# A change to a kernel

A Trainium2 kernel in raw Bass for eight cores. Each change is traced through the code before it is run; then its result is given, and at the end why.

## The inputs

From the reference program:

~~~python
kernel_name = 'mk_rec_standalone_d1_rec_r8_338394'
_drawn_inputs = setup_inputs
def setup_inputs(seed: int=0):
    np.random.seed(seed)
    _w = jnp.asarray
    def _rec_inputs():
        import jax
        import jax.numpy as jnp
        _rk = jax.random.key(seed)
        r_dense_features = -0.000520686 + 1.00062 * jax.random.normal(jax.random.fold_in(_rk, 1), (2048, 512), jnp.float32)
        r_sparse_features = jax.random.randint(jax.random.fold_in(_rk, 2), (26, 2048, 50), 0, 12500, jnp.int32)
        return (r_dense_features, r_sparse_features)
    r_dense_features, r_sparse_features = _rec_inputs()
    def _L0_rec_setup():
        import jax, jax.numpy as jnp
        import numpy as np
        NUM_TABLES = 26
        NUM_EMB = 12500
        EMB_DIM = 64
        DENSE_DIM = 512
        BATCH = 512
        BAG = 50
        HIDDEN_OUT = 512
        def _mlp(x, w1, b1, w2, b2):
            h = jax.nn.relu(x @ w1.T + b1)
            return jax.nn.relu(h @ w2.T + b2)
        key = jax.random.key(seed)
        ks = jax.random.split(key, 12)
        dense_features = jax.random.normal(ks[0], (BATCH, DENSE_DIM), dtype=jnp.float32)
        sparse_features = jax.random.randint(ks[1], (NUM_TABLES, BATCH, BAG), 0, NUM_EMB, dtype=jnp.int64)
        emb_tables = jax.random.normal(ks[2], (NUM_TABLES, NUM_EMB, EMB_DIM), dtype=jnp.float32) * 0.01
        d_w1 = jax.random.normal(ks[3], (DENSE_DIM, DENSE_DIM), dtype=jnp.float32) * (1.0 / np.sqrt(DENSE_DIM))
        d_b1 = jnp.zeros((DENSE_DIM,), dtype=jnp.float32)
        d_w2 = jax.random.normal(ks[4], (EMB_DIM, DENSE_DIM), dtype=jnp.float32) * (1.0 / np.sqrt(DENSE_DIM))
        d_b2 = jnp.zeros((EMB_DIM,), dtype=jnp.float32)
        feat_dim = EMB_DIM * NUM_TABLES + EMB_DIM
        o_w1 = jax.random.normal(ks[5], (HIDDEN_OUT, feat_dim), dtype=jnp.float32) * (1.0 / np.sqrt(feat_dim))
        o_b1 = jnp.zeros((HIDDEN_OUT,), dtype=jnp.float32)
        o_w2 = jax.random.normal(ks[6], (1, HIDDEN_OUT), dtype=jnp.float32) * (1.0 / np.sqrt(HIDDEN_OUT))
        o_b2 = jnp.zeros((1,), dtype=jnp.float32)
        return dict(dense_features=dense_features, sparse_features=sparse_features, emb_tables=emb_tables, d_w1=d_w1, d_b1=d_b1, d_w2=d_w2, d_b2=d_b2, o_w1=o_w1, o_b1=o_b1, o_w2=o_w2, o_b2=o_b2)
    _L0_rec_all = _L0_rec_setup()
    _L0_rec_in = {k: v for k, v in _L0_rec_all.items() if k in ('emb_tables', 'd_w1', 'd_b1', 'd_w2', 'd_b2', 'o_w1', 'o_b1', 'o_w2', 'o_b2')}
    del _L0_rec_all
    return {'r_dense_features': r_dense_features, 'r_sparse_features': r_sparse_features, 'L0_rec_emb_tables': _L0_rec_in['emb_tables'], 'L0_rec_d_w1': _L0_rec_in['d_w1'], 'L0_rec_d_b1': _L0_rec_in['d_b1'], 'L0_rec_d_w2': _L0_rec_in['d_w2'], 'L0_rec_d_b2': _L0_rec_in['d_b2'], 'L0_rec_o_w1': _L0_rec_in['o_w1'], 'L0_rec_o_b1': _L0_rec_in['o_b1'], 'L0_rec_o_w2': _L0_rec_in['o_w2'], 'L0_rec_o_b2': _L0_rec_in['o_b2']}
def setup_inputs(seed=0):
    import zlib
    import numpy as np
    out = dict(_drawn_inputs(seed))
    spreads = {'L0_rec_d_b1': (0.0, 0.1), 'L0_rec_d_b2': (0.0, 0.1), 'L0_rec_o_b1': (0.0, 0.1)}
    factors = {}
    for name, (base, spread) in spreads.items():
        noise = np.random.default_rng([zlib.crc32(name.encode()), seed]).standard_normal(out[name].shape)
        drawn = base * np.exp(spread * noise) if base else spread * noise
        out[name] = jnp.asarray(drawn.astype(out[name].dtype))
    for name, factor in factors.items():
        out[name] = (out[name] * factor).astype(out[name].dtype)
    return out
~~~

## The kernel

This version passes the check below. Lines that stand in the diff are not repeated here, as marked.

~~~python
from contextlib import ExitStack
import numpy as np
import concourse.bass as bass
import concourse.mybir as mybir
P = 128
ALU = mybir.AluOpType
ACT = mybir.ActivationFunctionType
AXX = mybir.AxisListType.X
F32 = mybir.dt.float32
F32R = mybir.dt.float32r
BF16 = mybir.dt.bfloat16
U8 = mybir.dt.uint8
U16 = mybir.dt.uint16
I32 = mybir.dt.int32
CORES = 8
NT, NV, D = 26, 12500, 64
ROWS, BAG = 2048, 50
DI, HID = 512, 512
NB = ROWS // CORES
UNITS = NB // P
GATHERED = 4
NS = NT - GATHERED
LOW = -(-NV // P)
NVP = P * LOW
# ... lines 25 to 34 stand in the diff
K1 = IDX_ROWS + 1
ONES = float(np.uint32(0x3F803F80).view(np.float32))
# ... lines 37 to 90 stand in the diff
    def dram(name, shape, dt=F32, kind="ExternalInput"):
        return nc.dram_tensor(name, shape, dt, kind=kind).ap()
    tables = dram("tables", [NT, NVP, D])
    pair_idx = dram("pair_idx", [NS, IDX_ROWS, PAIRS], I32)
    bag_idx_in = dram("bag_idx", [P, GATHERS * BAG], I32)
    dense_t = dram("dense_t", [DI, NB])
    dw1_t = dram("dw1_t", [DI, DI])
    dw2_t = dram("dw2_t", [DI, D])
    db1 = dram("db1", [P, DI // P])
    db2 = dram("db2", [D, 1])
    ow1_first = dram("ow1_first", [D + 1, HID])
    ow1_counted = dram("ow1_counted", [NS, P, HID])
    ow1_gathered = dram("ow1_gathered", [GATHERED * D, HID])
    ow2_in = dram("ow2", [P, HID])
    ob2_in = dram("ob2", [P, 1])
    out = dram("out", [NB, 1], kind="ExternalOutput")
    with ExitStack() as ctx:
        def sb(name, shape, dt):
            return ctx.enter_context(nc.sbuf_tensor(name, shape, dt))
        def sem(name):
# ... lines 111 to 119 stand in the diff
        iota = sb("iota", [P, P, 2], U16)
        ident = sb("ident", [P, P], F32)
        feat_t = sb("feat_t", [P, W_RING, NB], F32)
        w1 = sb("w1", [P, W_RING, HID], F32)
        w_ends = sb("w_ends", [P, HID], F32)
# ... lines 125 to 131 stand in the diff
        ob2 = sb("ob2_sb", [P, 1], F32)
# ... lines 133 to 139 stand in the diff
        tails_set = sem("tails_set")
        last_tail_set = sem("last_tail_set")
        idx_loaded = sem("idx_loaded")
        digits_set = sem("digits_set")
        block_loaded = [sem(f"block_loaded{i}") for i in range(RAWS)]
        block_rounded = sem("block_rounded")
        block_split = sem("block_split")
        low_hot = sem("low_hot")
        high_hot = sem("high_hot")
# ... lines 149 to 155 stand in the diff
        bag_idx_loaded = sem("bag_idx_loaded")
        base_set = sem("base_set")
# ... lines 158 to 164 stand in the diff
        ones_set = sem("ones_set")
        w_loaded = [sem(f"w_loaded{i}") for i in range(W_RING)]
        first_w_loaded = sem("first_w_loaded")
        last_w_loaded = sem("last_w_loaded")
        first_hidden_added = sem("first_hidden_added")
        hidden_added = sem("hidden_added")
        hidden_ready = sem("hidden_ready")
        final_step = sem("final_step")
# ... lines 173 to 198 stand in the diff
                if t >= 1:
                    sp.wait_ge(digits_set, 2 * t)
                sp.dma_start(idx[0:IDX_ROWS, :], pair_idx[t]).then_inc(idx_loaded, 16)
            def load_block(n):
                t, b = divmod(n, BLOCKS)
                if n >= RAWS:
                    sp.wait_ge(block_split, n - RAWS + 1)
                sp.dma_start(raw[:, n % RAWS, :, :],
                             tables[t].rearrange("(p l) d -> p l d", l=LOW)[:, b * BL:(b + 1) * BL, :]) \
                  .then_inc(block_loaded[n % RAWS], 16)
            def load_weights(n):
                if n < W_RING:
                    sp.wait_ge(dense_product, 5)
                else:
                    sp.wait_ge(hidden_added, n - W_RING + 1)
                kind, i = order[n]
                rows = feature_rows(order[n])
                src = ow1_counted[i] if kind == "counted" else ow1_gathered[D * (i // UNITS):D * (i // UNITS + 1), :]
                sp.dma_start(w1[0:rows, n % W_RING, :], src).then_inc(w_loaded[n % W_RING], 16)
            load_idx(0)
            weights = 0
            for n in range(BLOCKS_ALL):
                while weights < len(order) and n >= BLOCKS and \
# ... lines 222 to 234 stand in the diff
            for n in range(weights, len(order)):
                load_weights(n)
            sp.wait_ge(final_step, 2 * UNITS + 1)
            sp.dma_start(out.rearrange("(k p) a -> p (k a)", p=P), y[:, :], allow_slow_non_contiguous=True) \
              .then_inc(y_stored, 16)
            sp.wait_ge(y_stored, 16)
        @block.gpsimd
        def _(pool):
            pool.dma_start(bag_idx[:, :], bag_idx_in).then_inc(bag_idx_loaded, 16)
# ... lines 244 to 250 stand in the diff
            pool.wait_ge(ones_set, 1)
            pool.memset(ident[:, :], 0.0).then_inc(consts_set, 1)
            pool.wait_ge(consts_set, 1)
            pool.affine_select(out=ident[:, :], in_=ident[:, :], compare_op=ALU.not_equal, fill=1.0,
                               base=0, pattern=[[-1, P]], channel_multiplier=1).then_inc(ident_ready, 1)
            pool.wait_ge(ident_ready, 1)
            pool.iota(base.rearrange("p (t n) -> p t n", t=GATHERED), pattern=[[NVP, GATHERED], [0, UNITS * BAG]],
                      base=NS * NVP, channel_multiplier=0).then_inc(base_set, 1)
            pool.wait_ge(base_set, 1)
            pool.wait_ge(bag_idx_loaded, 16)
            pool.tensor_tensor(bag_idx[:, :], bag_idx[:, :], base, ALU.add).then_inc(rows_ready, 1)
# ... lines 262 to 268 stand in the diff
                    pool.wait_ge(group_added, ADDS * g + max(k, 1))
                for n in range(m * GROUP, (m + 1) * GROUP):
                    j = n % GROUP
                    pool.indirect_dma_start(rows_in[:, m % GROUP_RING, j * D:(j + 1) * D], None, all_rows,
                                            bass.IndirectOffsetOnAxis(ap=bag_idx[:, n:n + 1], axis=0)) \
                        .then_inc(group_landed[m % GROUP_RING], 16)
            for i in range(GROUP_RING):
                pool.wait_ge(group_landed[i], 16 * GROUP * len(range(i, GATHERS * GROUPS, GROUP_RING)))
# ... lines 277 to 317 stand in the diff
                if o >= 2:
                    pe.wait_ge(dense_done, o - 1 if o < 4 else 4)
                for b in range(4):
                    if o < 4:
                        last = pe.matmul(hidden[o % 2][:, 0:NB], dw1[:, b, o * P:(o + 1) * P], x_t[:, b, :],
                                         start=(b == 0), stop=(b == 3))
                    else:
                        last = pe.matmul(hidden[0][0:D, 0:NB], dw2[:, b, :], dense_hid[b], start=(b == 0), stop=(b == 3))
# ... lines 326 to 338 stand in the diff
                rows = feature_rows(f)
                cols = slice(k * P, (k + 1) * P) if f[0] == "counted" else slice(0, P)
                if k == 0 or f[0] == "gathered":
                    pe.wait_ge(w_loaded[n % W_RING], 16 * (n // W_RING + 1))
                    if f[0] == "counted":
                        pe.wait_ge(sums_copied, f[1] + 1)
                    else:
                        pe.wait_ge(gathered_copied, f[1] + 1)
                mm = pe.matmul(hidden[k][:, :], feat_t[0:rows, n % W_RING, cols], w1[0:rows, n % W_RING, :],
                               start=False, stop=(n == len(order) - 1))
                if n == len(order) - 1:
                    mm.then_inc(hidden_ready, 1)
                elif k == UNITS - 1 or f[0] == "gathered":
                    mm.then_inc(hidden_added, 1)
            def first_hidden():
                pe.wait_ge(first_w_loaded, 16)
                pe.wait_ge(ones_set, 1)
                pe.wait_ge(dense_done, 5)
                for k in range(UNITS):
                    mm = pe.matmul(hidden[k][:, :], dense_out[:, k * P:(k + 1) * P], w_ends[0:D + 1, :], start=True, stop=False)
                mm.then_inc(first_hidden_added, 1)
            for step in range(STEPS):
                if step < COUNTED_STEPS:
# ... lines 362 to 372 stand in the diff
                        if hidden_step(f, k) == step:
                            add_hidden(f, k)
        @block.scalar
        def _(act):
            act.dma_start(x_t[:, :, :], dense_t.rearrange("(b p) n -> p b n", p=P)).then_inc(dense_loaded, 16)
            act.dma_start(dw1[:, :, :], dw1_t.rearrange("(b p) o -> p b o", p=P)).then_inc(dense_loaded, 16)
            act.dma_start(dw2[:, :, :], dw2_t.rearrange("(b p) o -> p b o", p=P)).then_inc(dense_loaded, 16)
            act.dma_start(b1[:, :], db1).then_inc(dense_loaded, 16)
            act.dma_start(b2[:, :], db2).then_inc(dense_loaded, 16)
            def dense_layer(o):
                act.wait_ge(dense_product, o + 1)
                if o < 4:
                    dst, src, bias = dense_hid[o], hidden[o % 2][:, 0:NB], b1[:, o:o + 1]
                else:
                    dst, src, bias = dense_out[0:D, :], hidden[0][0:D, 0:NB], b2[:, 0:1]
                act.activation(dst, src, ACT.Relu, bias=bias).then_inc(dense_done, 1)
# ... lines 389 to 432 stand in the diff
            copy_sums(NS - 1)
        @block.vector
        def _(dve):
            rows = slice(0, IDX_ROWS)
            def split_high(t):
                dve.wait_ge(idx_loaded, 16 * (t + 1))
                dve.tensor_scalar(high[rows, t % 2, :], idx[rows, :], 1.0 / LOW, -(LOW - 1) / (2 * LOW),
                                  ALU.mult, ALU.add).then_inc(digits_set, 1)
            def split_low(t):
# ... lines 442 to 471 stand in the diff
                dve.wait_ge(block_rounded, n + 1)
                dve.tensor_tensor(planes[:, n % RING, :, 1, :].bitcast(F32R), raw[:, n % RAWS, :, :], planes[:, n % RING, :, 0, :], ALU.subtract) \
                    .then_inc(block_split, 1)
            def add_group(g, k):
                m = GROUPS * g + k
                if k == 1:
                    dve.wait_ge(group_landed[(m - 1) % GROUP_RING], 16 * GROUP * ((m - 1) // GROUP_RING + 1))
                    if g > 0:
                        dve.wait_ge(gathered_summed, g)
                else:
                    dve.wait_ge(group_added, ADDS * g + k - 1)
# ... lines 483 to 525 stand in the diff
            for k in range(UNITS):
                n = 2 * k
                dve.wait_ge(hidden_ready, k + 1)
                dve.scalar_tensor_tensor(weighted[:, k, :], hidden[k][:, :], 0.0, w_ends[:, :], ALU.max, ALU.mult) \
                    .then_inc(final_step, 1)
                dve.wait_ge(final_step, n + 1)
                dve.tensor_reduce(y[:, k:k + 1], weighted[:, k, :], AXX, ALU.add).then_inc(final_step, 1)
            dve.wait_ge(final_step, 2 * UNITS)
            dve.tensor_scalar(y[:, :], y[:, :], ob2[:, 0:1], 0.0, ALU.add, ALU.max).then_inc(final_step, 1)
    return nc
def kernel(r_dense_features, r_sparse_features, L0_rec_emb_tables, L0_rec_d_w1, L0_rec_d_b1, L0_rec_d_w2, L0_rec_d_b2,
           L0_rec_o_w1, L0_rec_o_b1, L0_rec_o_w2, L0_rec_o_b2):
    from concourse.bass_utils import run_bass_kernel_spmd
    def lay(a):
        return np.ascontiguousarray(np.asarray(a))
    dense, sparse = np.asarray(r_dense_features), np.asarray(r_sparse_features)
    tables = np.zeros((NT, NVP, D), np.float32)
    tables[:, :NV] = np.asarray(L0_rec_emb_tables)
    ow1_t = np.asarray(L0_rec_o_w1).T
    shared = {
        "tables": tables,
        "dw1_t": lay(np.asarray(L0_rec_d_w1).T),
        "dw2_t": lay(np.asarray(L0_rec_d_w2).T),
        "db1": lay(np.asarray(L0_rec_d_b1).reshape(DI // P, P).T),
        "db2": lay(np.asarray(L0_rec_d_b2).reshape(D, 1)),
        "ow1_first": lay(np.concatenate([ow1_t[:D], np.asarray(L0_rec_o_b1).reshape(1, HID)])),
        "ow1_counted": lay(np.concatenate([ow1_t[D:D + NS * D].reshape(NS, D, HID)] * PLANES, axis=1)),
        "ow1_gathered": lay(ow1_t[D + NS * D:]),
        "ow2": lay(np.repeat(np.asarray(L0_rec_o_w2).reshape(1, HID), P, axis=0)),
        "ob2": lay(np.repeat(np.asarray(L0_rec_o_b2).reshape(1, 1), P, axis=0)),
    }
# ... lines 557 to 563 stand in the diff
        bag_idx = mine[NS:].reshape(GATHERED, UNITS, P, BAG).transpose(2, 0, 1, 3).reshape(P, GATHERS * BAG)
        maps.append({**shared, "pair_idx": pair_idx, "bag_idx": lay(bag_idx),
                     "dense_t": lay(dense[c * NB:(c + 1) * NB].T)})
    res = run_bass_kernel_spmd(build(), maps, core_ids=list(range(CORES)))
    return np.concatenate([res.results[c]["out"] for c in range(CORES)], axis=0)
~~~

## The check

Each version is built for the chip and then run in the instruction-level simulator with its race detector on. The run must end, and the outputs must be finite and agree with the reference within bounds. A version can fail by a data race, a semaphore race, a deadlock, NaN or inf, wrong values, a read of memory that it has not written, or a refusal by the build. The simulator fills memory that was never written with NaN and refuses most reads of bytes that still belong to an earlier tile.

## Change 1, to the kernel above

~~~diff
--- before.py
+++ after.py
@@ -25,10 +25,8 @@
 BL = 14
 BLOCKS = LOW // BL
 PLANES = 2
-PARTS = 2
-PART_BLOCKS = (4, 3)
-PART_FIRST = (0, PART_BLOCKS[0])
-PART_ROWS = tuple(n * BL for n in PART_BLOCKS)
+ROW_BLOCK = 7
+ROW_BLOCKS = LOW // ROW_BLOCK
 PAIRS = NB // 2
 HALF = 64
 IDX_ROWS = HALF + BAG
@@ -37,54 +35,53 @@
 SHIFTS = float(np.uint32(0x4B004B00).view(np.float32))
 PAD = 1 << 14
 SECOND = 256.0
-QUARTERS = 4
-QPAIRS = PAIRS // QUARTERS
-CP = 16
-STRIDE = 64
-QCHUNKS = QPAIRS // CP
-PCHUNKS = QUARTERS * QCHUNKS
-TCHUNKS = PARTS * PCHUNKS
-ROUNDS = PARTS * QUARTERS
+CP = 8
+CC = 2 * CP
+CHUNKS = PAIRS // CP
+STRIDE = 128
 SLOTS = 2
-HIGHS = 4
-LOWS = 2
+HALF_CHUNKS = 2
+HPAIRS = HALF_CHUNKS * CP
+ROUNDS = CHUNKS // HALF_CHUNKS
+HIGHS = 5
+DENSE_HIGHS = 2
+LOWS = 3
 RAWS = 4
 RING = 4
 LATE = 1
-SPREAD = PCHUNKS - LATE
-ACT_LEAD = 6
-DVE_LEAD = 2
-HIGH_ROUNDS = (-2, 0, 2, 3)
-DENSE_STEPS = (2, 3, 4, 5, 7)
+ACT_LEAD = 5
+DVE_LEAD = 3
+HIGH_LEAD = 1
+DENSE_STEPS = (0, 1, 2, 3, 5)
 GATHERS = GATHERED * UNITS
-GROUP = 10
+GROUP = 5
 GROUPS = BAG // GROUP
-GROUP_RING = 4
-HALVED = GROUP // 2
-DENSE_GROUP = 3
+GROUP_RING = 6
+DENSE_GROUPS = 2
 ADDS = GROUPS - 1
-ADD_ROUNDS = 4
+ADD_ROUNDS = 2
+UNIT_STEPS = CHUNKS // 2
 TURN_STEP = 2
 W_RING = 2
-assert LOW == BLOCKS * BL and sum(PART_BLOCKS) == BLOCKS and NB % P == 0 and 2 * D == P and max(PART_ROWS) <= STRIDE \
-    and BAG % GROUP == 0 and ADDS * ADD_ROUNDS <= ROUNDS * ((NS - 1) // GATHERS)
-COUNTED_STEPS = NS * TCHUNKS
-STEPS = COUNTED_STEPS + PCHUNKS + 1
-def sums_start(g):
-    return PCHUNKS * (g + 1) + LATE
+assert LOW == BLOCKS * BL == ROW_BLOCKS * ROW_BLOCK and NB % P == 0 and 2 * D == P and BL == 2 * ROW_BLOCK \
+    and LOW <= STRIDE and ROW_BLOCKS == CHUNKS - 2 and BAG % GROUP == 0
+GATHERS = GATHERED * UNITS
+COUNTED_STEPS = NS * CHUNKS
+STEPS = COUNTED_STEPS + LATE + ROW_BLOCKS + 1
+def place(k):
+    return (k + ROW_BLOCKS) % CHUNKS
 def block_due(n):
     t, b = divmod(n, BLOCKS)
-    part = 1 if b >= PART_FIRST[1] else 0
-    return sums_start(PARTS * t + part) + SPREAD * (b - PART_FIRST[part]) // PART_BLOCKS[part]
-def gathered_table(g):
-    return -(-(NS - 1) * (g + 1) // GATHERS)
+    return CHUNKS * (t + 1) + LATE + BL // ROW_BLOCK * b
+def unit_step(g):
+    return UNIT_STEPS * (2 * (NS - 1) * (g + 1) // GATHERS)
 def schedule():
     features = {}
     for t in range(NS - 1):
-        features["counted", t] = TCHUNKS * (t + 2)
+        features["counted", t] = CHUNKS * (t + 2)
     features["counted", NS - 1] = STEPS - 1
     for g in range(GATHERS):
-        features["gathered", g] = TCHUNKS * gathered_table(g) + PCHUNKS
+        features["gathered", g] = unit_step(g) + TURN_STEP + 4
     return features, sorted(features, key=features.get)
 def build():
     nc = bass.Bass("TRN2", target_bir_lowering=False)
@@ -111,9 +108,9 @@
             return ctx.enter_context(nc.semaphore(name))
         raw = sb("raw", [P, RAWS, BL, D], F32)
         planes = sb("planes", [P, RING, BL, PLANES, D], F32)
-        counts = [sb(f"counts{i}", [P, PART_ROWS[i], NB], F32) for i in range(PARTS)]
-        hot_high = sb("hot_high", [P, HIGHS, QPAIRS // 2, P, 2], BF16)
-        hot_low = sb("hot_low", [P, LOWS, QPAIRS * max(PART_ROWS)], BF16)
+        counts = sb("counts", [P, CHUNKS, ROW_BLOCK, CHUNKS, CC], F32)
+        hot_high = sb("hot_high", [P, HIGHS, HPAIRS // 2, P, 2], BF16)
+        hot_low = sb("hot_low", [P, LOWS, HPAIRS // 2, LOW, 2], BF16)
         idx = sb("idx", [P, PAIRS], I32)
         high = sb("high", [P, 2, PAIRS], U16)
         low = sb("low", [P, 2, PAIRS], U16)
@@ -125,7 +122,7 @@
         bag_idx = sb("bag_idx_sb", [P, GATHERS * BAG], I32)
         rows_in = sb("rows_in", [P, GROUP_RING, GROUP * D], F32)
         bag_part = sb("bag_part", [P, GROUP * D], F32)
-        base = rows_in[:, 0, 0:GATHERS * BAG].bitcast(I32)
+        base = rows_in[:, :, :].rearrange("p r d -> p (r d)")[:, 0:GATHERS * BAG].bitcast(I32)
         dense_out = sb("dense_out", [D + 1, NB], F32)
         b1 = sb("b1", [P, DI // P], F32)
         b2 = sb("b2", [D, 1], F32)
@@ -133,7 +130,8 @@
         y = sb("y", [P, UNITS], F32)
         slots = ctx.enter_context(nc.psum_tensor("slots", [P, SLOTS, CP * STRIDE], F32))
         hidden = [ctx.enter_context(nc.psum_tensor(f"hidden{k}", [P, 512], F32)) for k in range(UNITS)]
-        acc = [ctx.enter_context(nc.psum_tensor(f"acc{i}", [P, 512], F32)) for i in range(2)]
+        acc = ctx.enter_context(nc.psum_tensor("acc", [P, 512], F32))
+        turned = ctx.enter_context(nc.psum_tensor("turned", [P, 512], F32))
         consts_set = sem("consts_set")
         iota_ready = sem("iota_ready")
         ident_ready = sem("ident_ready")
@@ -149,7 +147,7 @@
         weighted_second = sem("weighted_second")
         slot_filled = sem("slot_filled")
         slot_emptied = sem("slot_emptied")
-        block_summed = sem("block_summed")
+        rows_summed = sem("rows_summed")
         sums_copied = sem("sums_copied")
         gathered_summed = sem("gathered_summed")
         gathered_copied = sem("gathered_copied")
@@ -158,7 +156,6 @@
         rows_ready = sem("rows_ready")
         group_landed = [sem(f"group_landed{i}") for i in range(GROUP_RING)]
         group_added = sem("group_added")
-        bag_halved = sem("bag_halved")
         dense_loaded = sem("dense_loaded")
         dense_product = sem("dense_product")
         dense_done = sem("dense_done")
@@ -173,26 +170,29 @@
         y_stored = sem("y_stored")
         x_t = w1[:, :, :].rearrange("p a o -> p (a o)").rearrange("p (b n) -> p b n", b=4)
         dense_hid = [feat_t[:, 0, :], feat_t[:, 1, :]] + \
-            [rows_in[:, DENSE_GROUP, 0:NB], rows_in[:, DENSE_GROUP, NB:2 * NB]]
+            [rows_in[:, GROUP_RING - 2 + i, 0:NB] for i in range(2)]
         dw2 = w_ends[:, 0:4 * D].rearrange("p (b o) -> p b o", b=4)
-        dw1 = hot_high[:, HIGHS - 1, :, :, :].rearrange("p b c e -> p (b c e)").bitcast(F32).rearrange("p (b o) -> p b o", b=4)
+        dw1 = hot_high[:, HIGHS - DENSE_HIGHS:HIGHS, :, :, :].rearrange("p a b c e -> p (a b c e)").bitcast(F32) \
+            .rearrange("p (b o) -> p b o", b=4)
         weighted = hot_high[:, :, :, :, :].rearrange("p a b c e -> p (a b c e)").bitcast(F32)[:, 0:UNITS * HID] \
             .rearrange("p (k o) -> p k o", k=UNITS)
         block = ctx.enter_context(nc.Block())
         BLOCKS_ALL = NS * BLOCKS
         features, order = schedule()
         place_of = {f: n for n, f in enumerate(order)}
-        def low_slot(r):
-            rows = PART_ROWS[r // QUARTERS % PARTS]
-            return hot_low[:, r % LOWS, 0:QPAIRS * rows].rearrange("p (b l e) -> p b l e", l=rows, e=2)
+        def stored(t, k):
+            if t % 2 == 0:
+                return counts[:, 0:ROW_BLOCKS, :, place(k), :]
+            return counts[:, place(k), :, 0:ROW_BLOCKS, :].rearrange("p r a n -> p a r n")
+        def counted_row(t, a, r):
+            return counts[:, a, r, :, :] if t % 2 == 0 else counts[:, :, r, a, :]
         def feature_rows(f):
             return PLANES * D if f[0] == "counted" else D
         def hidden_step(f, k):
             if f[0] == "gathered":
                 return features[f] if f[1] % UNITS == k else None
             return min(features[f] + k, STEPS - 1)
-        def gathered_bank(g):
-            return acc[gathered_table(g) % 2][0:D, NB:NB + P]
+        gathered_bank = turned[0:D, 0:P]
         @block.sync
         def _(sp):
             def load_idx(t):
@@ -222,13 +222,15 @@
                         (weights < W_RING or features[order[weights - W_RING]] + 2 < block_due(n - RAWS) - DVE_LEAD):
                     load_weights(weights)
                     weights += 1
-                load_block(n)
-                if n % BLOCKS == 1 and n // BLOCKS + 1 < NS:
-                    load_idx(n // BLOCKS + 1)
-                if n == BLOCKS:
+                if n == RAWS:
                     sp.wait_ge(dense_product, 5)
                     sp.dma_start(w_ends[0:D + 1, :], ow1_first).then_inc(first_w_loaded, 16)
                     sp.dma_start(ob2[:, :], ob2_in).then_inc(last_w_loaded, 16)
+                load_block(n)
+                if n == 1:
+                    load_idx(1)
+                if n % BLOCKS == RAWS and n // BLOCKS + 2 < NS:
+                    load_idx(n // BLOCKS + 2)
                 if n == 2 * BLOCKS:
                     sp.wait_ge(first_hidden_added, 1)
                     sp.dma_start(w_ends[:, :], ow2_in).then_inc(last_w_loaded, 16)
@@ -244,7 +246,7 @@
             pool.iota(iota[:, :, :], pattern=[[1, P], [0, 2]], base=0, channel_multiplier=0).then_inc(iota_ready, 1)
             pool.wait_ge(iota_ready, 1)
             tails = hot_high[96:P, :, :, :, :].rearrange("p a b c e -> p a (b c e)").bitcast(F32)
-            for i in range(HIGHS - 1):
+            for i in range(HIGHS - DENSE_HIGHS):
                 pool.memset(tails[:, i, :], ONES).then_inc(tails_set, 1)
                 pool.wait_ge(tails_set, i + 1)
             pool.memset(dense_out[D:D + 1, :], 1.0).then_inc(ones_set, 1)
@@ -262,7 +264,7 @@
             pool.wait_ge(rows_ready, 1)
             all_rows = tables.rearrange("t v d -> (t v) d")
             for m in range(GATHERS * GROUPS):
-                if m == DENSE_GROUP:
+                if m == GROUP_RING - DENSE_GROUPS:
                     pool.wait_ge(dense_done, 5)
                 if m >= GROUP_RING:
                     g, k = divmod(m - GROUP_RING, GROUPS)
@@ -277,41 +279,31 @@
         @block.tensor
         def _(pe):
             def count_chunk(step):
-                t, c = divmod(step, TCHUNKS)
-                part, c = divmod(c, PCHUNKS)
-                q = QUARTERS * t + c // QCHUNKS
-                r = step // QCHUNKS
-                if step % QCHUNKS == 0:
-                    pe.wait_ge(high_hot, q + 1)
+                r = step // HALF_CHUNKS
+                if step % HALF_CHUNKS == 0:
+                    pe.wait_ge(high_hot, r + 1)
                     pe.wait_ge(weighted_second, r + 1)
                 if step >= SLOTS:
                     pe.wait_ge(slot_emptied, step - SLOTS + 1)
                 for i in range(CP):
-                    pair = CP * (step % QCHUNKS) + i
-                    last = pe.matmul(slots[:, step % SLOTS, i * STRIDE:i * STRIDE + PART_ROWS[part]],
-                                     hot_high[0:K1, q % HIGHS, pair // 2, :, pair % 2],
-                                     low_slot(r)[0:K1, pair // 2, :, pair % 2], start=True, stop=True)
+                    pair = CP * (step % HALF_CHUNKS) + i
+                    last = pe.matmul(slots[:, step % SLOTS, i * STRIDE:i * STRIDE + LOW],
+                                     hot_high[0:K1, r % HIGHS, pair // 2, :, pair % 2],
+                                     hot_low[0:K1, r % LOWS, pair // 2, :, pair % 2], start=True, stop=True)
                 last.then_inc(slot_filled, 1)
-            def sum_rows(g, lo, hi):
-                t, part = divmod(g, PARTS)
-                for n in range(lo, hi):
-                    row = PART_FIRST[part] * BL + n
-                    b = BLOCKS * t + row // BL
-                    if n == 0:
-                        pe.wait_ge(slot_emptied, PCHUNKS * (g + 1))
-                    if row == 0 and t >= 2:
-                        pe.wait_ge(sums_copied, t - 1)
-                    if row % BL == 0:
-                        pe.wait_ge(block_split, b + 1)
-                    mm = pe.matmul(acc[t % 2][:, 0:NB], planes[:, b % RING, row % BL, :, :].rearrange("p s d -> p (s d)").bitcast(F32R),
-                                   counts[part][:, n, :].bitcast(F32R), start=(row == 0), stop=(row == LOW - 1))
-                    if row % BL == BL - 1:
-                        mm.then_inc(block_summed, 1)
-            def sums_at(step):
-                g, i = divmod(step - LATE, PCHUNKS)
-                if 1 <= g <= PARTS * NS and i < SPREAD:
-                    rows = PART_ROWS[(g - 1) % PARTS]
-                    sum_rows(g - 1, rows * i // SPREAD, rows * (i + 1) // SPREAD)
+            def sum_rows(t, a):
+                if a == 0:
+                    pe.wait_ge(slot_emptied, CHUNKS * (t + 1))
+                    if t >= 1:
+                        pe.wait_ge(sums_copied, t)
+                n = BLOCKS * t + a * ROW_BLOCK // BL
+                if a * ROW_BLOCK % BL == 0:
+                    pe.wait_ge(block_split, n + 1)
+                for r in range(ROW_BLOCK):
+                    row = a * ROW_BLOCK + r
+                    mm = pe.matmul(acc[:, 0:NB], planes[:, n % RING, row % BL, :, :].rearrange("p s d -> p (s d)").bitcast(F32R),
+                                   counted_row(t, a, r).bitcast(F32R), start=(row == 0), stop=(row == LOW - 1))
+                mm.then_inc(rows_summed, 1)
             def dense_product_of(o):
                 if o == 0:
                     pe.wait_ge(dense_loaded, 16 * 5)
@@ -326,13 +318,12 @@
                 last.then_inc(dense_product, 1)
             def turn_gathered(g):
                 pe.wait_ge(ident_ready, 1)
-                pe.wait_ge(bag_halved, g + 1)
-                pe.wait_ge(sums_copied, gathered_table(g) - 1)
+                pe.wait_ge(group_added, ADDS * (g + 1))
                 if g > 0:
                     pe.wait_ge(gathered_copied, g)
-                for j in range(HALVED):
-                    mm = pe.matmul(gathered_bank(g), bag_part[:, j * D:(j + 1) * D], ident[:, :],
-                                   start=(j == 0), stop=(j == HALVED - 1))
+                for j in range(GROUP):
+                    mm = pe.matmul(gathered_bank, bag_part[:, j * D:(j + 1) * D], ident[:, :],
+                                   start=(j == 0), stop=(j == GROUP - 1))
                 mm.then_inc(gathered_summed, 1)
             def add_hidden(f, k):
                 n = place_of[f]
@@ -362,11 +353,13 @@
                     count_chunk(step)
                 if step in DENSE_STEPS:
                     dense_product_of(DENSE_STEPS.index(step))
-                if step == DENSE_STEPS[4] + PCHUNKS:
+                if step == DENSE_STEPS[4] + ROUNDS:
                     first_hidden()
-                sums_at(step)
+                t, a = divmod(step - LATE, CHUNKS)
+                if t >= 1 and a < ROW_BLOCKS:
+                    sum_rows(t - 1, a)
                 for g in range(GATHERS):
-                    if step == TCHUNKS * gathered_table(g) + TURN_STEP:
+                    if step == unit_step(g) + TURN_STEP:
                         turn_gathered(g)
                 for f in order:
                     for k in range(UNITS):
@@ -389,44 +382,43 @@
             def round_block(n):
                 act.wait_ge(block_loaded[n % RAWS], 16 * (n // RAWS + 1))
                 if n >= RING:
-                    act.wait_ge(block_summed, n - RING + 1)
+                    act.wait_ge(rows_summed, BL // ROW_BLOCK * (n - RING + 1))
                 act.activation(planes[:, n % RING, :, 0, :].bitcast(F32R), raw[:, n % RAWS, :, :], ACT.Copy) \
                     .then_inc(block_rounded, 1)
             def features_free(f):
                 if place_of[f] >= W_RING:
                     act.wait_ge(hidden_added, place_of[f] - W_RING + 1)
             def copy_sums(t):
-                act.wait_ge(block_summed, BLOCKS * (t + 1))
+                act.wait_ge(rows_summed, ROW_BLOCKS * (t + 1))
                 features_free(("counted", t))
-                act.activation(feat_t[:, place_of["counted", t] % W_RING, :], acc[t % 2][:, 0:NB], ACT.Copy) \
+                act.activation(feat_t[:, place_of["counted", t] % W_RING, :], acc[:, 0:NB], ACT.Copy) \
                     .then_inc(sums_copied, 1)
             def copy_gathered(g):
                 act.wait_ge(gathered_summed, g + 1)
                 features_free(("gathered", g))
-                act.activation(feat_t[0:D, place_of["gathered", g] % W_RING, 0:P], gathered_bank(g), ACT.Copy) \
+                act.activation(feat_t[0:D, place_of["gathered", g] % W_RING, 0:P], gathered_bank, ACT.Copy) \
                     .then_inc(gathered_copied, 1)
             def take_counts(step):
-                t, c = divmod(step, TCHUNKS)
-                part, c = divmod(c, PCHUNKS)
-                rows = PART_ROWS[part]
+                t, k = divmod(step, CHUNKS)
                 act.wait_ge(slot_filled, step + 1)
-                if t >= 1 and c == 0:
-                    act.wait_ge(block_summed, BLOCKS * (t - 1) + sum(PART_BLOCKS[:part + 1]))
-                src = slots[:, step % SLOTS, :].bitcast(U8).rearrange("p (i l s) -> p l i s", i=CP, s=4)[:, 0:rows, :, 0:2]
-                dst = counts[part][:, :, 2 * CP * c:2 * CP * (c + 1)].bitcast(F32R).rearrange("p l (i s) -> p l i s", s=2)
-                act.activation(dst, src, ACT.Copy).then_inc(slot_emptied, 1)
+                if t >= 1 and place(k) < ROW_BLOCKS:
+                    act.wait_ge(rows_summed, ROW_BLOCKS * (t - 1) + place(k) + 1)
+                src = slots[:, step % SLOTS, :].bitcast(U8).rearrange("p (i l s) -> p l i s", i=CP, s=4)[:, 0:LOW, :, 0:2] \
+                    .rearrange("p (a r) i s -> p a r i s", r=ROW_BLOCK)
+                act.activation(stored(t, k).bitcast(F32R).rearrange("p a r (i s) -> p a r i s", s=2), src, ACT.Copy) \
+                    .then_inc(slot_emptied, 1)
             blocks = 0
             for i in range(COUNTED_STEPS):
-                while blocks < BLOCKS_ALL and (block_due(blocks) <= i + ACT_LEAD):
+                while blocks < BLOCKS_ALL and block_due(blocks) <= i + ACT_LEAD:
                     round_block(blocks)
                     blocks += 1
                 take_counts(i)
                 if i - 1 in DENSE_STEPS:
                     dense_layer(DENSE_STEPS.index(i - 1))
-                if i % TCHUNKS == PCHUNKS and i >= TCHUNKS:
-                    copy_sums(i // TCHUNKS - 1)
+                if i % CHUNKS == LATE + ROW_BLOCKS and i >= CHUNKS:
+                    copy_sums(i // CHUNKS - 1)
                 for g in range(GATHERS):
-                    if i == TCHUNKS * gathered_table(g) + TURN_STEP + 2:
+                    if i == unit_step(g) + TURN_STEP + 2:
                         copy_gathered(g)
             for n in range(blocks, BLOCKS_ALL):
                 round_block(n)
@@ -442,30 +434,27 @@
                 dve.wait_ge(digits_set, 2 * t + 1)
                 dve.scalar_tensor_tensor(low[rows, t % 2, :], high[rows, t % 2, :], -float(LOW), idx[rows, :],
                                          ALU.mult, ALU.add).then_inc(digits_set, 1)
-            def compare(dst, first, size, digit, t, q):
-                shape = [IDX_ROWS, QPAIRS // 2, size, 2]
-                a = iota[rows, first:first + size, :].unsqueeze(1).to_broadcast(shape)
-                b = digit[rows, t % 2, q * QPAIRS:(q + 1) * QPAIRS].rearrange("p (b e) -> p b e", e=2) \
+            def compare(dst, size, digit, r):
+                t, h = divmod(r, ROUNDS)
+                shape = [IDX_ROWS, HPAIRS // 2, size, 2]
+                a = iota[rows, 0:size, :].unsqueeze(1).to_broadcast(shape)
+                b = digit[rows, t % 2, h * HPAIRS:(h + 1) * HPAIRS].rearrange("p (b e) -> p b e", e=2) \
                     .unsqueeze(2).to_broadcast(shape)
                 return dve.tensor_tensor(dst, a, b, ALU.is_equal)
-            def high_one_hots(n):
-                t, q = divmod(n, QUARTERS)
-                if q == 0:
-                    dve.wait_ge(digits_set, 2 * t + 1)
-                if n >= HIGHS:
-                    u, p = divmod(n - HIGHS, QUARTERS)
-                    dve.wait_ge(slot_filled, TCHUNKS * u + PCHUNKS * (PARTS - 1) + QCHUNKS * (p + 1))
-                compare(hot_high[rows, n % HIGHS, :, :, :], 0, P, high, t, q).then_inc(high_hot, 1)
+            def high_one_hots(r):
+                if r % ROUNDS == 0:
+                    dve.wait_ge(digits_set, 2 * (r // ROUNDS) + 1)
+                if r >= HIGHS:
+                    dve.wait_ge(slot_filled, HALF_CHUNKS * (r - HIGHS + 1))
+                compare(hot_high[rows, r % HIGHS, :, :, :], P, high, r).then_inc(high_hot, 1)
             def low_one_hots(r):
-                g, q = divmod(r, QUARTERS)
-                t, part = divmod(g, PARTS)
                 if r % ROUNDS == 0:
-                    dve.wait_ge(digits_set, 2 * t + 2)
+                    dve.wait_ge(digits_set, 2 * (r // ROUNDS) + 2)
                 if r >= LOWS:
-                    dve.wait_ge(slot_filled, QCHUNKS * (r - LOWS + 1))
-                compare(low_slot(r)[rows], PART_FIRST[part] * BL, PART_ROWS[part], low, t, q).then_inc(low_hot, 1)
+                    dve.wait_ge(slot_filled, HALF_CHUNKS * (r - LOWS + 1))
+                compare(hot_low[rows, r % LOWS, :, :, :], LOW, low, r).then_inc(low_hot, 1)
             def weight_second(r):
-                second = hot_low[HALF:IDX_ROWS, r % LOWS, 0:QPAIRS * PART_ROWS[r // QUARTERS % PARTS]]
+                second = hot_low[HALF:IDX_ROWS, r % LOWS, :, :, :].rearrange("p b l e -> p (b l e)")
                 dve.wait_ge(low_hot, r + 1)
                 dve.tensor_scalar(second, second, SECOND, None, ALU.mult).then_inc(weighted_second, 1)
             def take_rest(n):
@@ -483,43 +472,38 @@
                 dve.wait_ge(group_landed[m % GROUP_RING], 16 * GROUP * (m // GROUP_RING + 1))
                 before = rows_in[:, (m - 1) % GROUP_RING, :] if k == 1 else bag_part[:, :]
                 dve.tensor_tensor(bag_part[:, :], before, rows_in[:, m % GROUP_RING, :], ALU.add).then_inc(group_added, 1)
-            def halve_bag(g):
-                dve.wait_ge(group_added, ADDS * (g + 1))
-                dve.tensor_tensor(bag_part[:, 0:HALVED * D], bag_part[:, 0:HALVED * D], bag_part[:, HALVED * D:GROUP * D], ALU.add) \
-                    .then_inc(bag_halved, 1)
-            dve.memset(hot_low[96:P, :, :].rearrange("p a b -> p (a b)").bitcast(F32), SHIFTS)
+            dve.memset(hot_low[96:P, :, :, :, :].rearrange("p a b l e -> p (a b l e)").bitcast(F32), SHIFTS)
             split_high(0)
             split_low(0)
             dve.wait_ge(iota_ready, 1)
-            quarters, blocks = 0, 0
+            highs, blocks = 0, 0
             for r in range(NS * ROUNDS):
                 t, i = divmod(r, ROUNDS)
                 if i == 3 and t + 1 < NS:
                     split_high(t + 1)
-                while quarters < NS * QUARTERS and max(HIGH_ROUNDS[quarters % QUARTERS] + ROUNDS * (quarters // QUARTERS), min(quarters, 1)) <= r:
-                    if quarters < HIGHS - 1:
-                        dve.wait_ge(tails_set, quarters + 1)
-                    if quarters == HIGHS - 1:
-                        dve.wait_ge(dense_product, 4)
-                        dve.memset(hot_high[96:P, quarters, :, :, :].rearrange("p b c e -> p (b c e)").bitcast(F32), ONES) \
+                while highs < NS * ROUNDS and highs <= r + min(r, HIGH_LEAD):
+                    if highs < HIGHS - DENSE_HIGHS:
+                        dve.wait_ge(tails_set, highs + 1)
+                    elif highs < HIGHS:
+                        if highs == HIGHS - DENSE_HIGHS:
+                            dve.wait_ge(dense_product, 4)
+                        dve.memset(hot_high[96:P, highs, :, :, :].rearrange("p b c e -> p (b c e)").bitcast(F32), ONES) \
                             .then_inc(last_tail_set, 1)
-                        dve.wait_ge(last_tail_set, 1)
-                    high_one_hots(quarters)
-                    quarters += 1
+                        dve.wait_ge(last_tail_set, highs - (HIGHS - DENSE_HIGHS) + 1)
+                    high_one_hots(highs)
+                    highs += 1
                 low_one_hots(r)
                 if i == 3 and t + 1 < NS:
                     split_low(t + 1)
-                while blocks < BLOCKS_ALL and block_due(blocks) <= QCHUNKS * r + DVE_LEAD:
+                while blocks < BLOCKS_ALL and block_due(blocks) <= HALF_CHUNKS * r + DVE_LEAD:
                     take_rest(blocks)
                     blocks += 1
                 weight_second(r)
                 for g in range(GATHERS):
-                    last = ROUNDS * gathered_table(g) - 1
+                    last = unit_step(g) // HALF_CHUNKS
                     for k in range(1, GROUPS):
                         if r == last - ADD_ROUNDS * (GROUPS - 1 - k):
                             add_group(g, k)
-                    if r == last:
-                        halve_bag(g)
             for n in range(blocks, BLOCKS_ALL):
                 take_rest(n)
             dve.wait_ge(last_w_loaded, 16 * 2)
@@ -557,7 +541,8 @@
     maps = []
     for c in range(CORES):
         mine = sparse[:, c * NB:(c + 1) * NB, :]
-        bags = mine[:NS].reshape(NS, PAIRS, 2, BAG).transpose(2, 0, 3, 1)
+        order = np.concatenate([np.arange(CP * place(k), CP * (place(k) + 1)) for k in range(CHUNKS)])
+        bags = mine[:NS].reshape(NS, PAIRS, 2, BAG)[:, order].transpose(2, 0, 3, 1)
         pair_idx = np.full((NS, IDX_ROWS, PAIRS), PAD, np.int32)
         pair_idx[:, 0:BAG] = bags[0]
         pair_idx[:, HALF:IDX_ROWS] = bags[1]
~~~

### Trace

1. Hunks in order.
 - Constants: CP=8, CC=16, CHUNKS=16, STRIDE=128, HPAIRS=16, ROUNDS=8, HIGHS=5, LOWS=3, GROUP=5, GROUP_RING=6. The functions `place`, `block_due`, `unit_step` and `schedule` are new or changed.
 - Buffers: one `counts` [128,16,7,16,16], smaller hot slots, `base` over two ring slots; PSUM `acc` and `turned` replace two `acc` banks.
 - Semaphores: `rows_summed` replaces `block_summed`; `bag_halved` goes.
 - Views: `dense_hid`, `dw1`, `stored`, `counted_row`, `gathered_bank`.
 - SP: the order of idx and w_ends loads. Pool: three tails, dense gate at m=4.
 - PE: `count_chunk`, `sum_rows`, `turn_gathered`. ACT: `take_counts`, waits. DVE: one-hot rings, tails, adds. Host: pair order.

2. Asserts: LOW=98=7*14=14*7, BL=14=2*7, ROW_BLOCKS=14=CHUNKS-2, 98<=128, 50%5=0. All hold.

3. SBUF bytes per partition: raw 14336, planes 28672, counts 114688, hot_high 20480, hot_low 9408, idx/high/low 1536, iota 512, ident 512, feat_t 2048, w1 4096, w_ends 2048, bag_idx 1600, rows_in 7680, bag_part 1280, dense_out 1024, four small tensors 128 when padded. Sum 210048. The Trainium skill's SBUF page gives 224 KiB less 16 KiB of scratch, about 208 KiB, so about 2,800 are left. PSUM: slots 2*1024*4 = 8192 B = 4 banks, hidden 2, acc 1, turned 1: eight exactly.

4. Does any matmul cross a bank? Outputs start at i*128 and are 98 wide; four fit in 512 columns, and the last ends at 482. Slot 0 takes two banks and slot 1 the other two, so ACT reading one and PE writing the other are apart. `slot_emptied, step - SLOTS + 1` guards reuse.

5. In-place counts. Even t writes `counts[:, 0:ROW_BLOCKS, :, place(k), :]`; odd t writes `counts[:, place(k), :, 0:ROW_BLOCKS, :]`. place is 14, 15, 0, 1, ..., 13. For t=1, k=0 writes first index 14, which table 0 never used. k=2 overwrites first index 0, exactly row block 0 of table 0, and waits `rows_summed` >= 1. k=15 overwrites index 13 and waits 14. For t=2, k=2 overwrites third index 0, row block 0 of table 1, and waits 15. Chunks 0 and 1 of t=3 reuse first indices 14 and 15 of table 1; take_counts of t=2, k=15 already waited 28, after all of table 1's sums. No overwrite comes early.

6. Could those waits deadlock? Row block a of table t-1 is summed at PE step 16t+1+a. Chunk k needs a=k-2, step 16t+k-1, while ACT first needs chunk 16t+k filled, a later PE instruction. The wait is already met on the PE's path.

7. `sum_rows(t, 0)` at step 16(t+1)+1 waits slot_emptied 16(t+1), so all sixteen chunks are stored. It also waits `sums_copied, t`: ACT runs copy_sums(t-1) at i=16t+15, after rows_summed 14t from PE step 16t+14. PE step 16t+17 comes later, so the single acc bank is not written during the copy. Last: sums at 353..366, feature at 367, with copy_sums(21) after the loop.

8. Column order. Position p of `counted_row` holds chunk k with place(k)=p; the host gives chunk k the pairs from `CP * place(k)`. Position p thus holds pairs 8p..8p+7 and column 2*pair+s is a batch row in natural order, both parities. The low byte counts the first bag and the next byte the second, each at most 50.

9. Blocks. block_due(n)=16(t+1)+1+2b equals the step of row block 2b, where PE waits block_split n+1. Block 0 is due at 17; DVE takes it at r=7 (2*7+3), ACT rounds it at i=12. ACT's `rows_summed, 2*(n-3)` requires block n-4, finished at due(n-4)+1, at most due(n)-7, before ACT's i=due(n)-5. No cycle.

10. One-hot rings. High r waits slot_filled 2(r-4), all of round r-5; low r waits 2(r-2), all of round r-3. Both match 5 and 3 slots. Highs 3 comes at r=2 and waits dense_product 4, issued at PE step 3; steps 0..3 need only rounds 0 and 1, already made. ACT dense_layer(0) and (1) at i=1 and 2 feed dense 2 and 3. The round tails are covered: tails_set for slots 0..2, `last_tail_set` 1 and 2 for slots 3 and 4.

11. Aliases. dw1 fills slots 3 and 4 exactly (8192 B), last read by product 4. base is 400 words in rows_in slots 0 and 1; gathers follow rows_ready. dense_hid[2] and dense_hid[3] are in slots 4 and 5; gather m=4 waits dense_done 5. weighted is 4096 B, exactly hot_high slot 0, after all counting.

12. SP. load_idx(1) at n=1 waits digits_set 2. load_idx(2) at n=4 waits 4, set at r=3; the preceding load_block(4) waits block_split 1 at r=7, before split_high(2) at r=11. In general block 7j+4 is released at r=8j+7 and its idx is used at 8j+11. w_ends waits dense_product 5 (step 5); first_hidden is at 13. Only one idx DMA is outstanding, since each digits_set follows the earlier landing.

13. Gathered. unit_step is 40, 80, 120, 168, 208, 248, 288, 336. Adds for g=0 run at r=4,6,...,20 and for g=1 at 24..40. Turn at 42, copy at 44, feature at 46. group_added 9(g+1) covers the last add; add k=1 of the next unit waits gathered_summed. The halving is removed, since GROUP=5 already leaves five 64-wide slices; the turn stays five accumulated matmuls over them. The turned bank waits gathered_copied g.

14. Feature order 32, 46, 48, 64, 80, 86, ..., 336, 342, 352, 367. No gathered step falls between a counted pair F and F+1, so hidden_added counts places in order. Weights n wait for n-1 additions; the gap from place n-2 to n is about 16 steps, enough for the SP condition. For the last place ACT waits hidden_added 28, reached at step 342.

15. Operand shapes. The odd-table activation has output strides a 16, r 256, i 2, s 1 and input strides a 28, r 4, i 512, s 1. Each folds by itself to three free dims: output (14,7,16), input (98,8,2). The SBUF page's layout of `step_elem`/`num_elem` pairs is 4-D, with partitions given by dim 0, so four free dims also fit it. The Trainium skill does not say what ACTIVATE takes, nor whether the builder minds a matmul with a [128,16,16] moving view and a 256-column output; element counts agree. Both remain the residual risk of a refusal.

16. Weighing: no race, cycle or value fault was found. The riskiest access is the transposed overwrite of counts, closed by `act.wait_ge(rows_summed, ROW_BLOCKS * (t - 1) + place(k) + 1)`. The forecast is a pass, with the builder's treatment of the new patterns as the main doubt.

Verdict before the run: it passes the check (chance of passing: 80 in 100).

### Result

The version passed the check. It also gave the right result on a Trainium2 chip.

## Why change 1 passed

A near version deadlocked:

~~~text
DeadlockException: Deadlock detected!
simulate(): machine quiescent with 5 timeline(s) still parked — deadlock:
  Core 0: PE waits for DVE, DVE waits for PE.
  Core 0: PE is stuck at I-1416 (EventSemaphore, just before kernel.py:288): weighted_second (Sem115) is 2 and must be >= 3. DVE I-9032 (TensorScalarPtr, kernel.py:457) would add 1, but comes 6 instructions after I-9026, where DVE is stuck; 173 more instructions would add to it.
[cut]
~~~

From that version to this one:

~~~diff
--- before.py
+++ after.py
@@ -53,5 +53,5 @@
 DVE_LEAD = 3
 HIGH_LEAD = 1
-DENSE_STEPS = (2, 3, 4, 5, 7)
+DENSE_STEPS = (0, 1, 2, 3, 5)
 GATHERS = GATHERED * UNITS
 GROUP = 5
@@ -223,11 +223,13 @@
                     load_weights(weights)
                     weights += 1
-                load_block(n)
-                if n % BLOCKS == 1 and n // BLOCKS + 1 < NS:
-                    load_idx(n // BLOCKS + 1)
-                if n == BLOCKS:
+                if n == RAWS:
                     sp.wait_ge(dense_product, 5)
                     sp.dma_start(w_ends[0:D + 1, :], ow1_first).then_inc(first_w_loaded, 16)
                     sp.dma_start(ob2[:, :], ob2_in).then_inc(last_w_loaded, 16)
+                load_block(n)
+                if n == 1:
+                    load_idx(1)
+                if n % BLOCKS == RAWS and n // BLOCKS + 2 < NS:
+                    load_idx(n // BLOCKS + 2)
                 if n == 2 * BLOCKS:
                     sp.wait_ge(first_hidden_added, 1)
~~~

The easiest place to break is the dense start. `dw1` lies over the last two of five `hot_high` slots. At r=2 `HIGH_LEAD` brings DVE to highs 3, the first of them, so it must pass `dve.wait_ge(dense_product, 4)` before `weight_second(2)`. PE needs that weighting at step 4.

`DENSE_STEPS = (0, 1, 2, 3, 5)` keeps this right: product 4 is issued at step 3, and steps 0 to 3 need only rounds 0 and 1. The near version had `(2, 3, 4, 5, 7)`, with product 4 at step 5. PE stopped at step 4 on `weighted_second` 2 against 3. The stuck DVE wait is not named. Counting six instructions back from I-9032 (low_hot wait, low compare, high compare, tail wait, memset, product wait) gives that product wait. The deciding rule is in the code: each engine issues its stream in order and a wait holds it.

The near version's SP order held two further cycles, not run. Its `load_idx(2)` followed `load_block(8)`, which needs block_split 5 at r=11, after `split_high(2)`. Its `w_ends` load followed `load_block(7)`, which needs block_split 4; ACT rounds block 3 at i=18, beyond PE's `first_hidden` at step 15. Here the `w_ends` load stands just before `load_block(4)` and needs only `dense_product` 5; `load_idx(2)` stands just after `load_block(4)`, which is released at r=7.

The trace in hindsight. The forecast was right. Step 10 decided it: "Highs 3 comes at r=2 and waits dense_product 4, issued at PE step 3", with the ACT layers at i=1 and 2 that feed `dense_product_of(2)` and `dense_product_of(3)`, the third and fourth products. Step 12 closed the index prefetch (r=7 against r=11).

Step 14 is false in "the gap from place n-2 to n is about 16 steps": the gaps run from 16 to 32, for example 48 to 80. The conclusion is unaffected.

The result settles step 15's doubts about the five-dimensional ACTIVATE views and the matmul's moving view. Step 3's sum fits, as the build confirms. No deciding step rested on a left-out line.

To carry over. When a one-hot ring runs ahead into slots that still hold dense weights, compare the PE step that issues the last read of those weights with the first PE step that needs the DVE round queued behind that wait; do the same for loads placed behind a block load on SP.
